# A change to a kernel

A Trainium2 kernel in raw Bass. Each change is traced through the code before it is run; then its result is given, and at the end why.

## The inputs

From the reference program:

~~~python
kernel_name = 'mk_cond_seq_d1_seqx_r4_7206e9'
~~~

The reference program's inputs, by name, type and shape:

~~~text
x: float32 [16, 256, 256]
cond_1024: float32 [16, 256]
L0_cond_W_ada: float32 [256, 256]
L0_cond_b_ada: float32 [256]
L0_cond_ln1_g: float32 [256]
L0_cond_ln1_b: float32 [256]
L0_cond_Wqkv: float32 [3072, 256]
L0_cond_qn_g: float32 [64]
L0_cond_qn_b: float32 [64]
L0_cond_kn_g: float32 [64]
L0_cond_kn_b: float32 [64]
L0_cond_Wout: float32 [256, 1024]
L0_cond_mlp_g: float32 [256]
L0_cond_mlp_b: float32 [256]
L0_cond_Wgate: float32 [8, 256]
L0_cond_fc1s: float32 [8, 1024, 256]
L0_cond_b1s: float32 [8, 1024]
L0_cond_fc2s: float32 [8, 256, 1024]
L0_cond_b2s: float32 [8, 256]
~~~

## The kernel

This version passes the check below. Parts that the changes do not touch are left out, as marked.

~~~python
import numpy as np
import concourse.bass as bass
from concourse import mybir
from contextlib import ExitStack
F32 = mybir.dt.float32
F32R = mybir.dt.float32r
BF16 = mybir.dt.bfloat16
I32 = mybir.dt.int32
U32 = mybir.dt.uint32
ALU = mybir.AluOpType
ACT = mybir.ActivationFunctionType
AX = mybir.AxisListType
P = 128
B, N, D = 16, 256, 256
H, HD = 16, 64
# ... lines 16 to 18 left out
EPS = 1e-5
TT = N // P
DC = D // P
HC = DD // P
UNITS = H // 2
GU = UNITS // 2
# ... lines 25 to 33 left out
FIRST_LOOPED, LAST_LOOPED = 2, B - 3
# ... lines 35 to 39 left out
def batch_slots(b):
    cur, nxt, prv = 0 <= b < B, b + 1 < B, 1 <= b <= B
# ... lines 42 to 46 left out
    if nxt:
        out += [(1, 2, "xT", "act")]
    return sorted(out)
def make_counts():
# ... lines 51 to 55 left out
    for b in range(-1, B + 1):
        cur, nxt, prv = 0 <= b < B, b + 1 < B, 1 <= b <= B
        for hp, pos, name, who in batch_slots(b):
            key = (hp, pos)
            hit("slot", b, key)
# ... lines 61 to 65 left out
            if name in ("q", "k"):
                hit("chunk", b, key)
        for hp, live in ((0, cur or b < 0), (4, nxt or prv)):
            if live:
                hit("newton", b, hp)
        for kind, live in (("x_loaded", nxt), ("xr_loaded", cur), ("tok_stored", prv)):
# ... lines 72 to 79 left out
COUNTS = make_counts()
def through(kind, b, key):
    if isinstance(b, int):
        return COUNTS[kind, b, key]
    first, second = COUNTS[kind, FIRST_LOOPED, key], COUNTS[kind, FIRST_LOOPED + 1, key]
    step = second - first
    assert COUNTS[kind, LAST_LOOPED, key] == first + step * (LAST_LOOPED - FIRST_LOOPED)
    return b * step + (first - step * FIRST_LOOPED)
# ... lines 88 to 94 left out
    who1, c1 = COUNTS["free", bi + 1, key]
    who0, c0 = COUNTS["free", bi - 1, key]
    assert who0 == who1 == who and c1 - count == count - c0
    return who, b * (c1 - count) + (count - (c1 - count) * bi)
def slot_bank(b, key):
# ... lines 100 to 105 stand in the diff
    return min(b + 2, B) if isinstance(b, int) else b + 2
def rows_before(b, hp):
    if hp == 0:
        return 0
    return b - 1
# ... lines 111 to 117 left out
def over_batches(eng, batch):
    batch(-1, cur=False, nxt=True, prv=False)
    batch(0, cur=True, nxt=True, prv=False)
    batch(1, cur=True, nxt=True, prv=True)
    with eng.Fori(FIRST_LOOPED, LAST_LOOPED + 1) as b:
        batch(b, cur=True, nxt=True, prv=True)
    batch(B - 2, cur=True, nxt=True, prv=True)
    batch(B - 1, cur=True, nxt=False, prv=True)
    batch(B, cur=False, nxt=False, prv=True)
def build(nc, x, condT, w_adaT, vecs, w_qk, w_vT, w_outT, w_gateT, experts, b2s, consts, out):
    ctx = ExitStack()
    with ctx:
# ... lines 130 to 134 left out
        def sem(name):
            return ctx.enter_context(nc.semaphore(name))
# ... lines 137 to 153 left out
        NH = 4 * GU * 2
        tok = sb("tok", [P, TT, D])
        xh2 = sb("xh2", [P, TT, D])
        var = sb("var", [P, NH + 4])
        log_var = sb("log_var", [P, NH + 4])
        guess = sb("guess", [P, NH + 4])
# ... lines 160 to 164 left out
        mv = sb("mv", [P, 4, 2])
# ... lines 166 to 179 left out
        xr_sb = sb("xr_sb", [P, TT, D])
# ... lines 181 to 188 left out
        ssum = sb("ssum", [P, NH])
        V = [sb(f"V{i}", [P, TT, GW]) for i in range(2)]
        qkT = [sb(f"qkT{i}", [P, 2 * N]) for i in range(2)]
        qk_hi = [sb(f"qk_hi{i}", [P, 2 * N], F32R) for i in range(2)]
        qk_lo = [sb(f"qk_lo{i}", [P, 2 * N], F32R) for i in range(2)]
        m = [sb(f"m{i}", [P, 2 * TT]) for i in range(2)]
        prob = [sb(f"prob{i}", [P, 2 * TT * N]) for i in range(2)]
        row_sum = [sb(f"row_sum{i}", [P, 2 * TT]) for i in range(2)]
        inverse = [sb(f"inverse{i}", [P, 2 * TT]) for i in range(2)]
        probT = sb("probT", [P, 2 * TT * N])
# ... lines 199 to 261 left out
        ch = [ps(f"ch{i}", [P, 512]) for i in range(2)]
        mx = ps("mx", [P, 1024])
        sc = ps("sc", [P, 1024])
# ... lines 265 to 273 left out
        xr_in = sem("xr_in")
# ... lines 275 to 283 left out
        wv_hi_ready = sem("wv_hi_ready")
        wqk_lo_ready = sem("wqk_lo_ready")
        wv_lo_ready = sem("wv_lo_ready")
        ones_ready = sem("ones_ready")
        qk_transposed = sem("qk_transposed")
# ... lines 289 to 294 stand in the diff
        normalised = sem("normalised")
        prob_transposed = sem("prob_transposed")
        probT_ready = sem("probT_ready")
        q_evacuated = sem("q_evacuated")
        q_vec_ready = sem("q_vec_ready")
        o_hi_ready = sem("o_hi_ready")
        lo_ready = sem("lo_ready")
        o_split = sem("o_split")
        wo_ready = sem("wo_ready")
        slot_filled = sem("slot_filled")
        act_read = sem("act_read")
        dve_read = sem("dve_read")
        chunk_summed = sem("chunk_summed")
        var_ready = sem("var_ready")
        log_var_done = sem("log_var_done")
        guess_ready = sem("guess_ready")
        rstd_ready = sem("rstd_ready")
        inverse_ready = sem("inverse_ready")
        hT_split = sem("hT_split")
        qn_ready = sem("qn_ready")
        qn_others_ready = sem("qn_others_ready")
# ... lines 316 to 319 left out
        free_sem = {"act": act_read, "dve": dve_read}
# ... lines 321 to 391 left out
        HALF = CAP // 2
# ... lines 393 to 445 left out
        def phase23_pool(pool, refine):
# ... lines 447 to 449 left out
            pool.wait_ge(row_out, B * 16)
            pool.wait_ge(tok_out, B * 16)
# ... lines 452 to 462 left out
            for e in range(E):
# ... lines 464 to 467 left out
                for k in range(KT):
                    pool.wait_ge(y_ready, e * KT + k + 1)
                    nc.gpsimd.indirect_dma_start(
# ... lines 471 to 473 left out
                        compute_op=ALU.add).then_inc(scattered, 16)
            pool.wait_ge(scattered, 16 * KT * E)
        def phase23_scalar(act, power_guess):
            power_guess(B - 1, 4, 1)
            act.wait_ge(logits_ready, 1)
            nc.scalar.activation(gates[:, :, :], gates[:, :, :], ACT.Exp).then_inc(exp_done, 1)
            def split_w1(pair, par):
                act.wait_ge(fc_in[par], (pair + 1) * 16)
                nc.scalar.activation(flat(w1_hi), raw_w(par)[0], ACT.Copy).then_inc(w1_hi_ready, 1)
            def split_w2(par):
                nc.scalar.activation(flat(w2_hi[par]), raw_w(par)[1], ACT.Copy).then_inc(w2_hi_ready, 1)
            def tokens(e):
# ... lines 486 to 490 left out
                for dst in (gT_hi, gT):
                    for c in range(DC):
                        ins = nc.scalar.activation(dst[:, c, :], mx[:, c * CAP:(c + 1) * CAP], ACT.Identity,
                                                   bias=vec[:, MLP_B + c:MLP_B + c + 1], scale=vec[:, MLP_G + c:MLP_G + c + 1])
# ... lines 495 to 498 left out
            for h in range(2):
                half = slice(h * HALF, (h + 1) * HALF)
                act.wait_ge(first_transposed, h + 1)
                nc.scalar.activation(gT[:, 0, half], first_tokens[h][0], ACT.Identity,
                                     bias=vec[:, MLP_B:MLP_B + 1], scale=vec[:, MLP_G:MLP_G + 1]).then_inc(first_full, 1)
                act.wait_ge(first_full, h + 1)
                nc.scalar.activation(gT_hi[:, 0, half], gT[:, 0, half], ACT.Copy).then_inc(first_hi_ready, 1)
            act.wait_ge(b1_in, 16)
            def expert(e, pair, par):
                for hc in range(HC):
# ... lines 509 to 512 left out
                    nc.scalar.activation(yT[:, hc % 2, :], fc1_bank(e, hc), ACT.Gelu_apprx_tanh, bias=b1).then_inc(gelu_done, 1)
# ... lines 514 to 518 left out
        def phase23_tensor(pe):
# ... lines 520 to 558 left out
            def expert(e, pair, par):
                pe.wait_ge(w1_hi_ready, e + 1)
                w_lo_wait(pe, 1, e)
                first = isinstance(e, int) and e == 0
                if first:
                    for h in range(2):
                        half = slice(h * HALF, (h + 1) * HALF)
# ... lines 566 to 576 left out
                for hc in range(4 if first else 0, HC):
                    pe.wait_ge(gelu_done, hc - 3 if first and hc < 6 else e * HC + hc - 1)
# ... lines 579 to 602 left out
        def phase23_vector(dve, chain, last_rows):
            V_ = nc.vector
            thr_i = kept[:, 3:4].bitcast(I32)
            dve.wait_ge(dve_read, 3 * B)
# ... lines 607 to 612 left out
            V_.tensor_tensor(gates[:, :, :], gates[:, :, :], top3, ALU.mult).then_inc(gates_ready, 1)
# ... lines 614 to 663 left out
            V_.tensor_tensor(rank[:, :, :], rank_a[:, :, :], above[:, :, :], ALU.add).then_inc(rank_ready, 1)
# ... lines 665 to 700 left out
            for h in range(2):
                half = slice(h * HALF, (h + 1) * HALF)
                dve.wait_ge(first_transposed, h + 1)
                V_.tensor_scalar(gT[:, 1, half], first_tokens[h][1], vec[:, MLP_G + 1:MLP_G + 2], vec[:, MLP_B + 1:MLP_B + 2],
                                 ALU.mult, ALU.add).then_inc(first_other_full, 1)
                dve.wait_ge(first_other_full, h + 1)
                V_.tensor_copy(gT_hi[:, 1, half], gT[:, 1, half]).then_inc(first_other_hi, 1)
# ... lines 708 to 710 left out
                V_.tensor_tensor(gT_lo[:, 0, half], gT[:, 0, half], gT_hi[:, 0, half].bitcast(F32), ALU.subtract).then_inc(first_lo_ready, 1)
            def expert(e, pair, par):
# ... lines 713 to 730 left out
                for k in range(KT):
# ... lines 732 to 736 left out
                    V_.tensor_tensor(ysum[:, k % 2, :], fc2_bank[k], b2, ALU.add).then_inc(fc2_read, 1)
                    dve.wait_ge(fc2_read, e * KT + k + 1)
                    V_.tensor_scalar(yout[par][:, k, :], ysum[:, k % 2, :], w, None, ALU.mult).then_inc(y_ready, 1)
            over_experts(dve, expert)
        def times_rstd(eng, par, c):
            r = rstd[par][:, c * 8:(c + 1) * 8].rearrange("p (h o) -> p h o", o=1).to_broadcast([P, 8, HD])
            return eng.tensor_tensor(qn[par][:, c, :].rearrange("p (h d) -> p h d", d=HD),
                                     raw[:, c, :].rearrange("p (h d) -> p h d", d=HD), r, ALU.mult)
        def sync_batch(sp):
            need = Need(sp)
            def batch(b, cur, nxt, prv):
# ... lines 748 to 756 left out
                if cur:
                    src = (x[bass.ds(b, 1)].rearrange("o (t p) d -> p (o t) d", p=P)
                           if not isinstance(b, int) else x[b].rearrange("(t p) d -> p t d", p=P))
                    sp.dma_start(xr_sb[:, :, :], src).then_inc(xr_in, 16)
# ... lines 761 to 781 left out
        def _(pool):
            need = Need(pool)
            def refine(b, hp, extra=0):
                count = through("newton", b, hp) + extra
                n = NH + 4
                dst, v, y, a = rstd[1 if hp == 0 else 0][:, 0:n], var[:, 0:n], guess[:, 0:n], na[:, 0:n]
                need(guess_ready, count)
                nc.gpsimd.tensor_tensor(a, y, y, ALU.mult).then_inc(pool_step, 1)
                need(pool_step, count * 3 - 2)
                nc.gpsimd.tensor_tensor(a, a, v, ALU.mult).then_inc(pool_step, 1)
                need(pool_step, count * 3 - 1)
                nc.gpsimd.tensor_tensor(a, three_halves[:, 0:n], a, ALU.subtract).then_inc(pool_step, 1)
                need(pool_step, count * 3)
                need(qn_ready, b * 2 + (0 if hp == 0 else 1))
                need(qn_others_ready, (b * 2 + (0 if hp == 0 else 1)) * 2)
                need(xh_ready, xh_before(b, hp))
                need(xh2_ready, rows_before(b, hp) + extra)
                nc.gpsimd.tensor_tensor(dst, a, y, ALU.mult).then_inc(rstd_ready, 1)
# ... lines 800 to 803 left out
            nc.gpsimd.tensor_tensor(centring[:, :], centring[:, :], ident, ALU.add).then_inc(centring_ready, 1)
            refine(-1, 0)
            for c in range(DC):
                pool.wait_ge(wv_hi_ready, c + 1)
                ins = nc.gpsimd.tensor_tensor(w_lo[:, c, 2 * H * HD:], raw_v(c), w_hi[:, c, 2 * H * HD:].bitcast(F32), ALU.subtract)
                ins.then_inc(wv_lo_ready, 1)
            def scale(b, hp, c):
                g = b * 2 + (1 if hp == 0 else 2)
                par = 1 if hp == 0 else 0
                need(rstd_ready, through("newton", b, hp))
                need(qk_transposed, (g - 1) * GU)
                times_rstd(nc.gpsimd, par, c).then_inc(qn_others_ready, 1)
            def batch(b, cur, nxt, prv):
# ... lines 817 to 823 stand in the diff
                        nc.gpsimd.tensor_tensor(pr, pr, r, ALU.mult).then_inc(normalised, 1)
# ... lines 825 to 842 stand in the diff
        def _(act):
            need = Need(act)
            def power_guess(b, hp, extra=0):
                count = through("newton", b, hp) + extra
                n = NH + 4
                need(var_ready, count)
                need(rstd_ready, count - 1)
                nc.scalar.activation(log_var[:, 0:n], var[:, 0:n], ACT.Ln, scale=2.0).then_inc(log_var_done, 1)
                need(log_var_done, count)
                nc.scalar.activation(guess[:, 0:n], log_var[:, 0:n], ACT.Exp, scale=-0.5).then_inc(guess_ready, 1)
            nc.scalar.preload_act_table_set("natural_log_exp_and_others")
            power_guess(-1, 0)
            act.wait_ge(cond_in, 48)
            nc.scalar.activation(sig[:, :, :], condT_sb[:, :, :], ACT.Exp, scale=-1.0).then_inc(cond_exp_done, 1)
            def weights_high(g, a):
                for c in range(DC):
                    act.wait_ge(w_centred, (2 * g + a) * DC + c + 1)
                    nc.scalar.activation(split_qk(w_hi, g, a, c), centred_qk(a, c), ACT.Copy).then_inc(wqk_hi_ready, 1)
            def value_weights_high():
                act.wait_ge(wv_in, DC * 16)
                for c in range(DC):
                    nc.scalar.activation(w_hi[:, c, 2 * H * HD:], raw_v(c), ACT.Copy).then_inc(wv_hi_ready, 1)
            def chunk(b, hp, pos):
                key = (hp, pos)
                bank = ch[slot_bank(b, key)]
                name, t = CHUNKS[key]
                g = group_of(b, hp)
                need(slot_filled, through("slot", b, key))
                if name != "v":
                    c = 2 * t + pos
                    need(qn_ready if c < 2 else qn_others_ready, g if c < 2 else 2 * g)
                    nc.scalar.activation(raw[:, c, :], bank[:, :], ACT.Copy)
                    need(chunk_summed, through("chunk", b, key) - 2)
                    nc.scalar.activation(sq[c % 2][:, :], bank[:, :], ACT.Square).then_inc(act_read, 1)
                else:
                    need(attended, (g - 1) * GU)
                    nc.scalar.activation(V[1 if hp in ODD_STEPS else 0][:, t, :], bank[:, :], ACT.Copy).then_inc(act_read, 1)
            def shifted_rows(b):
                need(slot_filled, through("slot", b, (1, 2)))
                need(bias1_ready, 1)
                need(hT_split, b + 1)
                bank = ch[slot_bank(b, (1, 2))]
                for c in range(DC):
                    bias = (bias1[:, c, b + 1:b + 2] if isinstance(b, int) else bias1[:, c, bass.ds(b + 1, 1)])
                    ins = nc.scalar.activation(hT[:, c, :], bank[:, c * N:(c + 1) * N], ACT.Identity,
                                               bias=bias, scale=vec[:, LN1_G + c:LN1_G + c + 1])
# ... lines 889 to 894 stand in the diff
                    ahead = (cur and nxt) or (cur and hp < UNITS - 1) or (nxt and hp == UNITS - 1)
                    live = (hp, 0) in CHUNKS and (cur if hp < 2 else nxt)
                    if ahead:
                        need(qk_transposed, u + 2)
                        need(lo_ready, u)
                        if entry:
                            need(q_vec_ready, 1)
                        nc.scalar.activation(qkT[par][:, 0:N], pq[:, 0:N], ACT.Identity,
                                             bias=q_vec[:, 1:2], scale=q_vec[:, 0:1]).then_inc(q_evacuated, 1)
                    if hp == 0 and cur:
                        chunk(b - 1, UNITS - 1, 1)
                    if hp in (1, 4, 5) and (cur if hp <= 2 else nxt):
                        chunk(b, hp - 1, 1)
                    if entry and hp == 1:
                        weights_high(0, 0)
                        shifted_rows(b)
                    if entry and hp == 2:
                        weights_high(0, 1)
# ... lines 913 to 918 stand in the diff
                    if live and not values:
                        chunk(b, hp, 0)
                    if hp == 6 and prv:
# ... lines 922 to 927 stand in the diff
                            need(slot_filled, through("slot", b - 1, (6, 2)))
                        if hp == 6 and prv:
                            need(slot_filled, through("slot", b, (2, 0)))
# ... lines 931 to 956 stand in the diff
        def _(dve):
            need = Need(dve)
            chain = Chain(dve, dve_step)
            nc.vector.memset(mv[:, :, :], 1.0)
            chain(nc.vector.memset(var[:, :], 1.0))
            for r in range(2):
                for c in range(2):
                    nc.vector.memset(centring[r * HD:(r + 1) * HD, c * HD:(c + 1) * HD], -1.0 / HD if r == c else 0.0).then_inc(centring_parts, 1)
            def silu_of_condition():
                dve.wait_ge(cond_exp_done, 1)
                chain(nc.vector.tensor_scalar(sig[:, :, :], sig[:, :, :], 1.0, None, ALU.add))
                chain(nc.vector.reciprocal(sig[:, :, :], sig[:, :, :]))
                nc.vector.tensor_tensor(silu[:, :, :], sig[:, :, :], condT_sb[:, :, :], ALU.mult).then_inc(silu_ready, 1)
# ... lines 970 to 972 left out
                nc.vector.tensor_scalar(q_vec[:, :], vec[:, GQ:GQ + 2], -HD ** -0.5, None, ALU.mult).then_inc(q_vec_ready, 1)
            def shift():
                dve.wait_ge(shift_done, 1)
                for c in range(DC):
                    ins = nc.vector.tensor_scalar(bias1[:, c, :], av[:, c * B:(c + 1) * B], vec[:, B_ADA + c:B_ADA + c + 1],
                                                  vec[:, LN1_B + c:LN1_B + c + 1], ALU.add, ALU.add)
# ... lines 979 to 984 left out
            def split_wout(pair):
                dve.wait_ge(wsmall_in, 32)
                nc.vector.tensor_copy(wo_hi[:, pair, :], wo_sb[:, pair, :]).then_inc(wo_ready, 1)
                dve.wait_ge(wo_ready, 2 * pair + 1)
                nc.vector.tensor_tensor(wo_lo[:, pair, :], wo_sb[:, pair, :], wo_hi[:, pair, :].bitcast(F32), ALU.subtract).then_inc(wo_ready, 1)
            def row_stats(rows, at):
                for t in range(TT):
# ... lines 992 to 996 left out
                for t in range(TT):
                    ins = nc.vector.bn_aggr(mv[:, at + t, :], bn[:, at + t, :])
                chain(ins)
            def token_rows(b):
                need(rstd_ready, through("newton", b, 4))
                need(row_out, (b - 1) * 16)
                for t in range(TT):
                    ins = nc.vector.tensor_scalar(xh2[:, t, :], tok[:, t, :], mv[:, 2 + t, 0:1],
                                                  rstd[0][:, NH + 2 + t:NH + 3 + t], ALU.subtract, ALU.mult)
                ins.then_inc(xh2_ready, 1)
            def normalise(b, hp):
                g = b * 2 + (1 if hp == 0 else 2)
                need(rstd_ready, through("newton", b, hp))
                need(qk_transposed, (g - 1) * GU)
# ... lines 1011 to 1016 stand in the diff
                nc.vector.tensor_tensor(hT_lo[:, :, :], hT[:, :, :], hT_hi[:, :, :].bitcast(F32), ALU.subtract).then_inc(hT_split, 1)
            def input_rows(factors):
                for t in range(TT):
                    ins = nc.vector.tensor_scalar(xh[:, t, :], x_sb[:, t, :], mv[:, t, 0:1],
                                                  factors[:, NH + t:NH + t + 1], ALU.subtract, ALU.mult)
                ins.then_inc(xh_ready, 1)
            def last_stats():
                row_stats(tok, 2)
                nc.vector.tensor_scalar(var[:, NH + 2:NH + 4], mv[:, 2:4, 1], 0.5, 0.5 * EPS, ALU.mult, ALU.add).then_inc(var_ready, 1)
            def last_rows():
                need(row_out, (B - 1) * 16)
                need(rstd_ready, through("newton", B - 1, 4) + 1)
                for t in range(TT):
                    ins = nc.vector.tensor_scalar(xh2[:, t, :], tok[:, t, :], mv[:, 2 + t, 0:1],
                                                  rstd[0][:, NH + 2 + t:NH + 3 + t], ALU.subtract, ALU.mult)
                ins.then_inc(xh2_ready, 1)
            def head_sums(b, hp, pos):
                name, t = CHUNKS[hp, pos]
                c = 2 * t + pos
                need(act_read, through("act", b, (hp, pos)))
                nc.vector.tensor_reduce(ssum[:, c * 8:(c + 1) * 8],
                                        sq[c % 2][:, :].rearrange("p (h d) -> p h d", d=HD), AX.X, ALU.add).then_inc(chunk_summed, 1)
            need(x_in, 16)
            row_stats(x_sb, 0)
# ... lines 1041 to 1046 stand in the diff
                    need(prob_ready, u)
                    need(normalised, u - 2)
                    nc.vector.reciprocal(inverse[(hp - 1) % 2][:, :], row_sum[(hp - 1) % 2][:, :]).then_inc(inverse_ready, 1)
            def flat_rows(t):
                return t[:, :, :].rearrange("p t d -> p (t d)")
            def batch(b, cur, nxt, prv):
                last_entry = isinstance(b, int) and b == B
                entry = isinstance(b, int) and b < 0
                for hp in range(UNITS):
                    u = b * UNITS + hp
                    if entry and hp == 2:
                        silu_of_condition()
                        low_parts(0, 0)
                        shift()
                        split_rows(b)
                        low_parts(0, 1)
# ... lines 1063 to 1076 stand in the diff
                        normalise(b, 4)
                    if hp in (1, 4, 5) and (cur if hp < 2 else nxt):
# ... lines 1079 to 1110 stand in the diff
                        need(o_hi_ready, u - 1)
                        pair = (hp - 2) % UNITS
                        nc.vector.tensor_tensor(o_lo[:, pair, :], av[:, 0:N], o_hi[:, pair, :].bitcast(F32), ALU.subtract).then_inc(o_split, 1)
                    if hp in (0, 3, 4, 7) and (cur if hp < 2 else nxt):
                        head_sums(b, hp, 0)
# ... lines 1116 to 1118 left out
                    if hp == 4 and prv:
                        need(dve_read, through("dve", b, (2, 0)))
                        if last_entry:
# ... lines 1122 to 1124 left out
                    if hp == 6 and prv:
                        need(slot_filled, through("slot", b, (6, 1)))
                        dst = (logit[:, (b - 1) * TT:b * TT, :].rearrange("p t e -> p (t e)") if isinstance(b, int)
                               else logit[:, :, :].rearrange("p t e -> p (t e)")[:, bass.ds((b - 1) * TT * E, TT * E)])
                        nc.vector.tensor_copy(dst, ch[slot_bank(b, (6, 1))][:, 0:TT * E]).then_inc(dve_read, 1)
                    if hp == 6 and has_second(b):
                        need(rstd_ready, through("newton", b, 4))
                        if cur:
                            need(slot_filled, through("slot", b, (1, 2)))
                        else:
# ... lines 1135 to 1145 stand in the diff
                if not isinstance(b, int):
                    chain.base = (b - FIRST_LOOPED) * per
                batch(b, cur, nxt, prv)
                if not isinstance(b, int):
                    assert chain.n - before == per, chain.n - before
# ... lines 1151 to 1154 left out
        def _(pe):
# ... lines 1156 to 1168 left out
            for mc in range(DC):
                for c in range(DC):
                    ins = nc.tensor.matmul(av[:, mc * B:(mc + 1) * B], wada_sb[:, c, mc * P:(mc + 1) * P], silu[:, c, :],
# ... lines 1172 to 1174 left out
            def take_bank(b, key):
                free = bank_free(b, key)
                if free:
                    need(free_sem[free[0]], free[1])
                return ch[slot_bank(b, key)]
            def chunk(b, hp, pos):
                bank = take_bank(b, (hp, pos))
# ... lines 1182 to 1193 left out
                col = "qkv".index(name) * H * HD + (GW if hp in ODD_STEPS else 0)
# ... lines 1195 to 1197 left out
                ins.then_inc(slot_filled, 1)
            def scores(u, par):
                need(lo_ready, u + 1)
                need(prob_ready, u)
                for it in range(TT):
                    for q_part, k_part in ((qk_lo, qk_hi), (qk_hi, qk_lo), (qk_hi, qk_hi)):
                        for hh in range(2):
                            rows = slice(hh * HD, (hh + 1) * HD)
                            at = (hh * TT + it) * N
                            ins = nc.tensor.matmul(sc[:, at:at + N], q_part[par][rows, it * P:(it + 1) * P], k_part[par][rows, N:2 * N],
                                                   start=(q_part is qk_lo), stop=(q_part is qk_hi and k_part is qk_hi))
                ins.then_inc(scored, 1)
            def project(bank, pairs, last):
                for pair in pairs:
                    for t in range(TT):
                        ins = three_passes(bank[:, t * D:(t + 1) * D], o_hi[:, pair, t * P:(t + 1) * P], o_lo[:, pair, t * P:(t + 1) * P],
                                           wo_hi[:, pair, :], wo_lo[:, pair, :], pair % GU == 0 and t == 0, pair % GU == GU - 1 and t == TT - 1)
                if last:
                    ins.then_inc(slot_filled, 1)
            def transposed(bank, rows):
                for c in range(DC):
                    for t in range(TT):
# ... lines 1220 to 1225 stand in the diff
                    if isinstance(b, int) and b < 0 and hp == 2:
                        centre_weights(0, 1)
                    if isinstance(b, int) and b < 0 and hp == 5:
                        centre_weights(1, 0)
                        centre_weights(1, 1)
                    live = (hp, 0) in CHUNKS and (cur if hp < 2 else nxt)
                    behind = (cur and hp > 1) or (hp < 2 and prv)
# ... lines 1233 to 1238 stand in the diff
                                for it in range(TT):
                                    at = (hh * TT + it) * N + jt * P
                                    to = (hh * TT + jt) * N + it * P
                                    ins = nc.tensor.transpose(mx[:, to:to + P], pr[:, at:at + P], ident)
                        ins.then_inc(prob_transposed, 1)
                    if ahead:
                        gpar, i = ((hp + 1) // GU) % 2, (hp + 1) % GU
                        need(qn_ready, b * 2 + (hp + 1) // GU + 1)
                        need(qn_others_ready, 2 * (b * 2 + (hp + 1) // GU + 1))
                        need(qk_evacuated, u + 1)
                        for c, at in ((0, 0), (2, 1), (1, 2), (3, 3)):
                            ins = nc.tensor.transpose(pq[:, at * P:(at + 1) * P], qn[gpar][:, c, i * P:(i + 1) * P], ident)
                        ins.then_inc(qk_transposed, 1)
                    if live:
                        chunk(b, hp, 0)
                    if hp == 6 and prv:
# ... lines 1255 to 1261 stand in the diff
                            need(wo_ready, 2 * UNITS)
                        project(second, (4, 5), False)
                    if hp == 6 and cur:
                        first = take_bank(b, (6, 2))
                        need(o_split, u - 4)
                        if isinstance(b, int) and b == 0:
                            need(wo_ready, UNITS)
                        project(first, (0, 1), False)
                    filled = nxt or hp < 3
                    if cur and not filled:
# ... lines 1272 to 1277 stand in the diff
                        if i == 0:
                            need(act_read, through("act", b, (1, 1)) if hp == 6 else through("act", b, (0, 0)) - 1)
                        for jt in range(TT):
                            for hh in range(2):
                                at = (hh * TT + jt) * N
                                ins = nc.tensor.matmul(av[hh * HD:(hh + 1) * HD, 0:N], V[gpar][:, jt, i * P + hh * HD:i * P + (hh + 1) * HD],
                                                       probT[:, at:at + N], start=(jt == 0), stop=(jt == TT - 1))
                        ins.then_inc(attended, 1)
                    if cur and filled:
                        scores(u, hp % 2)
                    if live:
                        chunk(b, hp, 1)
                    if hp == 1 and nxt:
                        bank = take_bank(b, (1, 2))
                        need(xh_ready, b + 2)
                        transposed(bank, xh)
                    if hp == 6 and prv:
                        bank = ch[slot_bank(b, (6, 1))]
                        need(act_read, through("act", b, (6, 0)))
                        for t in range(TT):
                            for c in range(DC):
                                ins = nc.tensor.matmul(bank[:, t * E:(t + 1) * E], tokT[:, c, t * P:(t + 1) * P], wg_sb[:, c, :],
                                                       start=(c == 0), stop=(c == DC - 1))
# ... lines 1301 to 1307 stand in the diff
            over_batches(pe, batch)
            phase23_tensor(pe)
def kernel(**inputs):
    import concourse.bacc as bacc
    from concourse.bass_utils import run_bass_kernel_spmd
# ... lines 1313 to 1320 left out
    w_qk = np.ascontiguousarray(a["Wqkv"][:2 * H * HD].reshape(2, 2, GU, P, D).transpose(1, 0, 3, 2, 4)).reshape(4, P, GU * D)
# ... lines 1322 to 1329 left out
    arrays = {
# ... lines 1331 to 1335 left out
        "w_vT": by_partition(a["Wqkv"][2 * H * HD:].T),
# ... lines 1337 to 1344 left out
    out = nc.dram_tensor("out", (B, N, D), F32, kind="ExternalOutput").ap()
# ... lines 1346 to 1348 left out
~~~

## The check

Each version is built for the chip and then run in the instruction-level simulator with its race detector on. The run must end, and the outputs must be finite and agree with the reference within bounds. A version can fail by a data race, a semaphore race, a deadlock, NaN or inf, wrong values, a read of memory that it has not written, or a refusal by the build. The simulator fills memory that was never written with NaN and refuses most reads of bytes that still belong to an earlier tile.

## Change 1, to the kernel above

~~~diff
--- before.py
+++ after.py
@@ -100,6 +100,8 @@
     return COUNTS["bank", b if isinstance(b, int) else FIRST_LOOPED, key]
 def has_second(b):
     return not isinstance(b, int) or b + 2 < B
+def last_unit(b, hp):
+    return isinstance(b, int) and b == B - 1 and hp == UNITS - 1
 def xh_before(b, hp):
     if hp == 0:
         return 0
@@ -289,6 +291,8 @@
         qk_evacuated = sem("qk_evacuated")
         hi_ready = sem("hi_ready")
         max_ready = sem("max_ready")
+        first_max_ready = sem("first_max_ready")
+        probT_other_ready = sem("probT_other_ready")
         scored = sem("scored")
         prob_ready = sem("prob_ready")
         attended = sem("attended")
@@ -817,7 +821,7 @@
                 for hp in range(UNITS):
                     u = b * UNITS + hp
                     par = (hp + 1) % 2
-                    if (cur and hp > 0) or (hp == 0 and prv):
+                    if (cur and hp > 0) or (hp == 0 and prv and cur):
                         need(inverse_ready, u)
                         pr = prob[(hp - 1) % 2][:, :].rearrange("p (g n) -> p g n", n=N)
                         r = inverse[(hp - 1) % 2][:, :].rearrange("p (g o) -> p g o", o=1).to_broadcast([P, 2 * TT, N])
@@ -825,18 +829,21 @@
                     if hp == 1 and cur:
                         refine(b, 0)
                         scale(b, 0, 2)
-                    if hp == 5 and (nxt or prv) and not (isinstance(b, int) and b == B):
+                    entry = isinstance(b, int) and b < 0
+                    if hp == 5 and nxt:
                         refine(b, 4)
-                    if hp == 5 and nxt:
+                    if hp == 5 and nxt and not entry:
                         scale(b, 4, 2)
                     if hp == 2 and cur:
                         scale(b, 0, 3)
-                    if hp == (5 if isinstance(b, int) and b < 0 else 6) and nxt:
+                    if hp == 6 and nxt and not entry:
                         scale(b, 4, 3)
                     if (cur and nxt) or (cur and hp < UNITS - 1) or (nxt and hp == UNITS - 1):
                         need(hi_ready, u + 2)
                         need(scored, u)
                         nc.gpsimd.tensor_tensor(qk_lo[par][:, :], qkT[par][:, :], qk_hi[par][:, :].bitcast(F32), ALU.subtract).then_inc(lo_ready, 1)
+                    if hp == 5 and cur and not nxt:
+                        refine(b, 4)
             over_batches(pool, batch)
             phase23_pool(pool, refine)
         @block.scalar
@@ -889,6 +896,28 @@
                 ins.then_inc(act_read, 1)
             def batch(b, cur, nxt, prv):
                 entry = isinstance(b, int) and b < 0
+                drain = isinstance(b, int) and b == B
+                def split_high(u, par):
+                    need(qk_evacuated, u + 2)
+                    need(scored, u)
+                    nc.scalar.activation(qk_hi[par][:, :], qkT[par][:, :], ACT.Copy).then_inc(hi_ready, 1)
+                def other_transposed(u):
+                    need(prob_transposed, u - 1)
+                    need(attended, u - 2)
+                    nc.scalar.activation(probT[:, 512:1024], mx[:, 512:1024], ACT.Copy).then_inc(probT_other_ready, 1)
+                def exponentials(u, hp, first):
+                    if last_unit(b, hp) and first == 0:
+                        need(first_max_ready, 1)
+                    else:
+                        need(max_ready, u + 1)
+                    if first == 0:
+                        need(prob_transposed, u - 1)
+                        need(inverse_ready, u - 1)
+                    for g in range(first, first + TT):
+                        ins = nc.scalar.activation(prob[hp % 2][:, g * N:(g + 1) * N], sc[:, g * N:(g + 1) * N], ACT.Exp,
+                                                   bias=m[hp % 2][:, g:g + 1], scale=-1.0, accum_out=row_sum[hp % 2][:, g:g + 1])
+                    if first > 0:
+                        ins.then_inc(prob_ready, 1)
                 for hp in range(UNITS):
                     u = b * UNITS + hp
                     par = (hp + 1) % 2
@@ -913,6 +942,8 @@
                         value_weights_high()
                     if entry and hp == 5:
                         weights_high(1, 0)
+                        power_guess(b, 4)
+                        weights_high(1, 1)
                     if hp == 2 and nxt and not entry:
                         shifted_rows(b)
                     values = hp in (1, 5)
@@ -922,6 +953,13 @@
                         need(slot_filled, through("slot", b, (6, 0)))
                         nc.scalar.activation(tokT[:, :, :].rearrange("p c n -> p (c n)"),
                                              ch[slot_bank(b, (6, 0))][:, :], ACT.Copy).then_inc(act_read, 1)
+                    tail = cur and not nxt
+                    if tail and hp > 1 and ahead:
+                        split_high(u, par)
+                    if drain and hp < 2:
+                        other_transposed(u)
+                    if tail and hp == UNITS - 1:
+                        exponentials(u, hp, 0)
                     if (cur and hp > 1) or (hp < 2 and prv):
                         need(attended, u - 1)
                         if hp == 2 and prv:
@@ -931,26 +969,20 @@
                         nc.scalar.activation(o_hi[:, (hp - 2) % UNITS, :], av[:, 0:N], ACT.Copy).then_inc(o_hi_ready, 1)
                     if live and values:
                         chunk(b, hp, 0)
-                    if ahead:
-                        need(qk_evacuated, u + 2)
-                        need(scored, u)
-                        nc.scalar.activation(qk_hi[par][:, :], qkT[par][:, :], ACT.Copy).then_inc(hi_ready, 1)
+                    if ahead and not (tail and hp > 1):
+                        split_high(u, par)
                     if hp == 1 and cur:
                         power_guess(b, 0)
-                    if hp == 5 and (nxt or prv) and not (isinstance(b, int) and b == B):
+                    if hp == 5 and nxt and not entry:
                         power_guess(b, 4)
-                    if entry and hp == 5:
-                        weights_high(1, 1)
                     if live and values:
                         chunk(b, hp, 1)
+                    if cur and not (tail and hp == UNITS - 1):
+                        exponentials(u, hp, 0)
                     if cur:
-                        need(max_ready, u + 1)
-                        need(prob_transposed, u - 1)
-                        need(inverse_ready, u - 1)
-                        for g in range(2 * TT):
-                            ins = nc.scalar.activation(prob[hp % 2][:, g * N:(g + 1) * N], sc[:, g * N:(g + 1) * N], ACT.Exp,
-                                                       bias=m[hp % 2][:, g:g + 1], scale=-1.0, accum_out=row_sum[hp % 2][:, g:g + 1])
-                        ins.then_inc(prob_ready, 1)
+                        exponentials(u, hp, TT)
+                    if tail and hp == 5:
+                        power_guess(b, 4)
             over_batches(act, batch)
             phase23_scalar(act, power_guess)
         @block.vector
@@ -1011,6 +1043,13 @@
                 for c in range(2):
                     ins = times_rstd(nc.vector, 1 if hp == 0 else 0, c)
                 ins.then_inc(qn_ready, 1)
+            def normalise_first():
+                need(rstd_ready, through("newton", -1, 4))
+                for c in range(2):
+                    ins = times_rstd(nc.vector, 0, c)
+                ins.then_inc(qn_ready, 1)
+                for c in range(2, 4):
+                    times_rstd(nc.vector, 0, c).then_inc(qn_others_ready, 1)
             def split_rows(b):
                 need(act_read, through("act", b, (1, 2)))
                 chain(nc.vector.tensor_copy(hT_hi[:, :, :], hT[:, :, :]))
@@ -1041,6 +1080,23 @@
             nc.vector.tensor_scalar(var[:, NH:NH + 2], mv[:, 0:2, 1], 0.5, 0.5 * EPS, ALU.mult, ALU.add).then_inc(var_ready, 1)
             need(rstd_ready, 1)
             input_rows(rstd[1])
+            def variances(b, hp):
+                need(rstd_ready, through("newton", b, hp - 1) - 1)
+                if hp == 5:
+                    ins = nc.vector.tensor_scalar(var[:, NH:NH + 4], mv[:, :, 1], 0.5, 0.5 * EPS, ALU.mult, ALU.add)
+                if hp == 1 or not isinstance(b, int) or b + 1 < B:
+                    need(chunk_summed, through("chunk", b, (hp - 1, 1)))
+                    ins = nc.vector.tensor_scalar(var[:, 0:NH], ssum[:, :], 0.5 / HD, 0.5 * EPS, ALU.mult, ALU.add)
+                ins.then_inc(var_ready, 1)
+            def first_projection(b):
+                need(slot_filled, through("slot", b, (6, 2)))
+                need(xr_in, (b + 1) * 16)
+                nc.vector.tensor_tensor(flat_rows(xr_sb), flat_rows(xr_sb), ch[slot_bank(b, (6, 2))][:, :], ALU.add).then_inc(dve_read, 1)
+            def last_probabilities(u):
+                need(inverse_ready, u)
+                for g in range(2 * TT):
+                    ins = nc.vector.tensor_scalar(prob[1][:, g * N:(g + 1) * N], prob[1][:, g * N:(g + 1) * N], inverse[1][:, g:g + 1], None, ALU.mult)
+                ins.then_inc(normalised, 1)
             def inverses(b, hp, cur, prv):
                 if (cur and hp > 0) or (hp == 0 and prv):
                     u = b * UNITS + hp
@@ -1063,14 +1119,24 @@
                     if (cur and hp > 1) or (hp < 2 and prv):
                         need(prob_transposed, u - 1)
                         need(attended, u - 2)
-                        nc.vector.tensor_copy(probT[:, :], mx[:, :]).then_inc(probT_ready, 1)
-                    rows_first = hp in (2, 6, 7)
+                        half = 512 if last_entry else 1024
+                        nc.vector.tensor_copy(probT[:, 0:half], mx[:, 0:half]).then_inc(probT_ready, 1)
+                    rows_first = (hp == 2 and prv) or (hp in (6, 7) and nxt)
+                    tail = cur and not nxt
                     if not rows_first:
                         inverses(b, hp, cur, prv)
                     if (cur and nxt) or (cur and hp < UNITS - 1) or (nxt and hp == UNITS - 1):
                         need(q_evacuated, u + 2)
                         nc.vector.tensor_scalar(qkT[(hp + 1) % 2][:, N:2 * N], pq[:, N:2 * N], vec[:, GK:GK + 1], vec[:, BK:BK + 1],
                                                 ALU.mult, ALU.add).then_inc(qk_evacuated, 1)
+                    if entry and hp == UNITS - 1:
+                        split_wout(0)
+                        split_wout(1)
+                    if last_entry and hp == 0:
+                        last_probabilities(u)
+                        first_projection(b - 1)
+                    if last_entry and hp == 1:
+                        token_rows(b - 1)
                     if hp == 2 and cur:
                         normalise(b, 0)
                     if hp == 6 and nxt and not entry:
@@ -1079,32 +1145,33 @@
                         head_sums(b, hp - 1, 1)
                     if hp == 0 and cur:
                         head_sums(b - 1, UNITS - 1, 1)
-                    if (hp == 1 and cur) or (hp == 5 and (nxt or prv) and not last_entry):
-                        need(rstd_ready, through("newton", b, hp - 1) - 1)
-                        if hp == 5:
-                            nc.vector.tensor_scalar(var[:, NH:NH + 4], mv[:, :, 1], 0.5, 0.5 * EPS, ALU.mult, ALU.add)
-                        if cur if hp == 1 else nxt:
-                            need(chunk_summed, through("chunk", b, (hp - 1, 1)))
-                        ins = nc.vector.tensor_scalar(var[:, 0:NH], ssum[:, :], 0.5 / HD, 0.5 * EPS, ALU.mult, ALU.add)
-                        ins.then_inc(var_ready, 1)
+                    if (hp == 1 and cur) or (hp == 5 and nxt):
+                        variances(b, hp)
                     if hp == 3 and prv:
                         need(slot_filled, through("slot", b, (2, 0)))
                         need(dve_read, through("dve", b - 1, (6, 2)))
                         need(tok_out, (b - 1) * 16)
                         need(xh2_ready, b - 1)
                         nc.vector.tensor_tensor(flat_rows(tok), flat_rows(xr_sb), ch[slot_bank(b, (2, 0))][:, :], ALU.add).then_inc(dve_read, 1)
-                    if hp == 7 and cur:
-                        need(slot_filled, through("slot", b, (6, 2)))
-                        need(xr_in, (b + 1) * 16)
-                        nc.vector.tensor_tensor(flat_rows(xr_sb), flat_rows(xr_sb), ch[slot_bank(b, (6, 2))][:, :], ALU.add).then_inc(dve_read, 1)
-                    if hp == 7 and prv and not last_entry:
+                    if hp == 7 and cur and nxt:
+                        first_projection(b)
+                    if hp == 7 and prv and nxt:
                         token_rows(b)
                     if rows_first:
                         inverses(b, hp, cur, prv)
+                    if isinstance(b, int) and b == 0 and hp > 2:
+                        split_wout(hp)
                     if cur:
                         need(scored, u + 1)
                         need(prob_ready, u - 1)
-                        nc.vector.tensor_reduce(m[hp % 2][:, :], sc[:, :].rearrange("p (g n) -> p g n", n=N), AX.X, ALU.min).then_inc(max_ready, 1)
+                        if last_unit(b, hp):
+                            for g, done in ((0, first_max_ready), (TT, max_ready)):
+                                nc.vector.tensor_reduce(m[hp % 2][:, g:g + TT], sc[:, g * N:(g + TT) * N].rearrange("p (g n) -> p g n", n=N),
+                                                        AX.X, ALU.min).then_inc(done, 1)
+                        else:
+                            nc.vector.tensor_reduce(m[hp % 2][:, :], sc[:, :].rearrange("p (g n) -> p g n", n=N), AX.X, ALU.min).then_inc(max_ready, 1)
+                    if tail and hp == 5:
+                        variances(b, hp)
                     if hp == 2 and nxt and not entry:
                         split_rows(b)
                     if (cur and hp > 1) or (hp < 2 and prv):
@@ -1135,11 +1202,11 @@
                             need(slot_filled, through("slot", -1, (1, 2)))
                         input_rows(rstd[0])
                     if entry and hp == 5:
-                        normalise(b, 4)
                         low_parts(1, 0)
+                        normalise_first()
                         low_parts(1, 1)
-                    if isinstance(b, int) and b == 0:
-                        split_wout(hp)
+                    if isinstance(b, int) and b == 0 and hp == 0:
+                        split_wout(2)
             per = 5
             def counted(b, cur, nxt, prv):
                 before = chain.n
@@ -1220,6 +1287,7 @@
                         ins = nc.tensor.transpose(bank[:, c * N + t * P:c * N + (t + 1) * P], rows[:, t, c * P:(c + 1) * P], ident)
                 ins.then_inc(slot_filled, 1)
             def batch(b, cur, nxt, prv):
+                drain = isinstance(b, int) and b == B
                 for hp in range(UNITS):
                     u = b * UNITS + hp
                     ahead = (cur and nxt) or (cur and hp < UNITS - 1) or (nxt and hp == UNITS - 1)
@@ -1233,6 +1301,8 @@
                     if behind:
                         need(normalised, u - 1)
                         need(probT_ready, u - 2)
+                        if drain and hp == 1:
+                            need(probT_other_ready, 1)
                         pr = prob[hp % 2]
                         for hh in range(2):
                             for jt in range(TT):
@@ -1255,7 +1325,16 @@
                         bank = take_bank(b, (6, 0))
                         need(dve_read, through("dve", b, (2, 0)))
                         transposed(bank, tok)
-                    if hp == 2 and prv:
+                    if drain and hp == 1:
+                        second = take_bank(b, (2, 0))
+                        need(o_split, u - 4)
+                        project(second, (4,), False)
+                    if drain and hp == 2:
+                        need(o_split, u - 4)
+                        project(second, (5,), False)
+                        need(o_split, u - 3)
+                        project(second, (6,), False)
+                    elif hp == 2 and prv:
                         second = take_bank(b, (2, 0))
                         need(o_split, u - 4)
                         if isinstance(b, int) and b == 1:
@@ -1272,6 +1351,8 @@
                         scores(u, hp % 2)
                     if behind:
                         need(probT_ready, u - 1)
+                        if drain:
+                            need(probT_other_ready, hp + 1)
                         need(o_split, u - 2)
                         i = (hp - 2) % GU
                         gpar = ((hp - 2) // GU) % 2
@@ -1301,7 +1382,7 @@
                         ins.then_inc(slot_filled, 1)
                     if hp == 2 and prv:
                         need(o_split, u - 2)
-                        project(second, (6, 7), True)
+                        project(second, (7,) if drain else (6, 7), True)
                     if hp == 6 and cur:
                         need(o_split, u - 2)
                         project(first, (2, 3), True)
~~~

### Trace

1. Inventory, in diff order.
- Helper `last_unit`: true at b=15, hp=7. New semaphores `first_max_ready`, `probT_other_ready`.
- Pool: drops the b=16, hp=0 multiply of `prob`; drops `scale(-1,4,2)` and `scale(-1,4,3)`; moves `refine(15,4)` after the `qk_lo` subtract.
- Act: `split_high` moves earlier for b=15, hp 2..6; `other_transposed` copies `mx[512:1024]` at b=16; `exponentials` comes in two halves; `power_guess` moves at b=-1 and b=15.
- DVE: `normalise_first`, `variances`, `first_projection`, `last_probabilities`; half `probT` copy at b=16; `rows_first` narrowed; `split_wout` spread; last minimum in two reductions; `token_rows(15)` at b=16, hp=1.
- PE: waits on `probT_other_ready`; pairs 4..7 of the last projection start at hp=1.

2. `normalised` now has two incrementing engines. Pool increments at u=1..127, 127 times. DVE adds one at u=128 through `last_probabilities`. Can DVE's increment stand in for Pool's 127th at PE's `need(normalised, 127)`? DVE at u=128 first runs `need(prob_transposed, u - 1)`, so 127. PE reaches 127 only after its own `need(normalised, u - 1)` = 127 at u=128. Pool's last increment therefore precedes DVE's, and PE's wait for 128 at hp=1 needs both.

3. Data of that move: unit 127 lies in `prob[1]`. `inverses` waits `prob_ready` 128 and increments `inverse_ready` to 128; `need(inverse_ready, u)` covers the same-engine pointer scalar read, which the Trainium skill's VectorE page says the drain does not protect. All operands are SBUF and the output is in place. PE reads `prob[hp % 2]` = `prob[1]` after `normalised` 128.

4. `qn_others_ready` also changes hands. DVE gives 1 and 2 at entry; Pool's next is `scale(0,0,2)`. Can Pool increment first? Pool at u=-1 waits `hi_ready` 1, which follows `qk_evacuated` 1, then PE's transposes, which waited `qn_others_ready` 2. Ordered. `raw` chunks 2 and 3 were read by DVE before those increments, and Act's next write of them waits 2g = 2 for g=1. `refine(0,4)`, which overwrites `rstd[0]`, waits `qn_ready` 1 and `qn_others_ready` 2.

5. Entry, hp=5, for a cycle. Act: chunk (4,1), `weights_high(1,0)`, `power_guess(-1,4)` (waits `var_ready` 2), `weights_high(1,1)`, chunk (5,0), chunk (5,1). DVE: `head_sums(-1,4,1)`, `variances(-1,5)` giving 2, `low_parts(1,0)`, `normalise_first` (waits `rstd_ready` 2), `low_parts(1,1)`. Pool: `refine(-1,4)` with `guess_ready` 2. Each wait points backwards. PE does both `centre_weights(1, ...)` before chunk (5,0), so Act reading weights first is compatible. The bodies of `low_parts` and `centre_weights` are left out.

6. Newton counts: (-1,0)=1, (-1,4)=2, (0,0)=3, ..., (15,0)=33, (15,4)=34, phase 2's extra 35. DVE: `variances(15,5)` occurs once, in the tail line, as `hp == 5 and nxt` is false there. It skips `var[:, 0:NH]`, which keeps finite values; `ins` is bound by the `hp == 5` branch. Middle trip b=7: both instructions, one increment, as before. For hp=1 only the second runs and binds `ins`. Act and Pool each do (15,4) once.

7. `split_high` early, b=15, hp=3, u=123: Act waits `qk_evacuated` 125 before evacuating `av`. DVE's step 123 before that evacuation waits `prob_transposed` 122, `attended` 121, `prob_ready` 123, `normalised` 121 and `q_evacuated` 125. None needs `o_hi_ready` of step 123. `need(scored, 123)` is PE's step 122, earlier. At hp=6 `rows_first` is now false; `prob_ready` 126 is Act's step 125. No cycle.

8. Last unit, u=127. DVE reduces `sc[0:512]`, then `sc[512:1024]`: PSUM banks 0 and 1 of `sc`. Act's first half reads bank 0 after `first_max_ready` 1 while DVE may read bank 1. The PSUM page's collision rule is per bank and quadrant, so these are disjoint. `m` columns 0:2 and 2:4 are disjoint too. The second half waits `max_ready` 128: 127 whole reductions plus one. Act takes the first half before `need(attended, 126)`; PE's `scores` for unfilled hp=7 precedes attention, and needs `lo_ready` 128 from Pool step 126 and `prob_ready` 127. It can proceed. Only the second half increments `prob_ready`.

9. `probT` halves at b=16. u=128: DVE copies `mx[0:512]` and Act `mx[512:1024]`, each after `prob_transposed` 127 and `attended` 126: separate banks, separate SBUF columns. PE attention waits `probT_ready` 127 and `probT_other_ready` 1. At u=129, before overwriting `mx`, PE waits 127 and 1; attention then waits 128 and 2. Act's second copy waits `attended` 127, so the earlier read of `probT` is over.

10. Last projection. `o_split` for unit k reaches k+1. hp=1: u-4 = 125, pair 4 is unit 124: exact. hp=2: 126 for pair 5, 127 for pair 6, and u-2 = 128 for pair 7. `start` is set only at pair 4, t=0; `stop` at pair 7, t=1. `second` stays bound between trips, and PE writes nothing else in that bank between. `take_bank` at hp=1 may wait for the gate copy of b=15 (`dve_read` 45); DVE does that at b=15, hp=6, before `last_probabilities`, whose `normalised` 128 PE already awaits. No cycle.

11. `first_projection(15)` keeps the order of `dve_read`: (6,2) of 15, then (2,0), (6,1) of 16, total 48 = `3 * B`. `tok` is added at b=16, hp=3 with `need(xh2_ready, 15)`: 14 from b=1..14, one from `token_rows(15)` at hp=1. `mv[2:4]` is rewritten at hp=4, later. Phase 2's `refine` waits `xh2_ready` 14+1 before replacing `rstd[0]`. Could the sync queue block `row_out` 224 or `xr_in` 256? Those lines are left out; nothing printed makes row 14's store or load 15 depend on row 15.

12. `split_wout`: order 0,1 (entry), 2 (b=0, hp=0 end), 3..7. Its inner wait 2*pair+1 matches every position. PE at b=0, hp=6 needs 8, reached at hp=3. At entry it reads `wo_sb` after `wsmall_in` 32, but whether those bytes share storage is not printed.

13. Narrowed `rows_first`: b=0, hp=2 now inverts before the K evacuation, waiting `prob_ready` 2 from Act's step 1. b=15, hp=7 waits `prob_ready` 127 and `normalised` 125, both earlier steps.

14. Weighing: no fault was found. The riskiest new access is Act's copy of `mx[:, 512:1024]` beside DVE's copy, closed by `need(probT_other_ready, hp + 1)` and the hp=1 wait before the transposes. Residual risk lies in the unprinted sync lines and aliases. The forecast is that this version would pass.

Verdict before the run: it passes the check (chance of passing: 85 in 100).

### Result

The version passed the check. It also gave the right result on a Trainium2 chip.

## Why change 1 passed

A near version deadlocked:

~~~text
DeadlockException: Deadlock detected!
simulate(): machine quiescent with 33 timeline(s) still parked — deadlock:
  core 0 I-128: parked on SemWait { wait: SyncWait { sync_type: semaphore, id: 145, ant_name: Some("dve_read"), wait_mode: sem_ge_imm, wait_value: Some(47), wait_reg: None }, receive_overhead_ns: 0 }
  core 0 I-1986: parked on SemWait { wait: SyncWait { sync_type: semaphore, id: 143, ant_name: Some("slot_filled"), wait_mode: sem_ge_imm, wait_value: Some(271), wait_reg: None }, receive_overhead_ns: 8 }
[cut]
~~~

From that version to this one:

~~~diff
--- before.py
+++ after.py
@@ -1331,7 +1331,7 @@
                         project(second, (4,), False)
                     if drain and hp == 2:
+                        need(o_split, u - 4)
+                        project(second, (5,), False)
                         need(o_split, u - 3)
-                        project(second, (5,), False)
-                        need(o_split, u - 1)
                         project(second, (6,), False)
                     elif hp == 2 and prv:
~~~

The easiest place to break was the split last projection in PE's drain. `o_split` is incremented once per unit, under `(cur and hp > 1) or (hp < 2 and prv)`, so u runs from 2 to 129 and the total is 128. At b=16, hp=2, u=130. This version waits `need(o_split, u - 4)` = 126 before pair 5, `need(o_split, u - 3)` = 127 before pair 6, and `need(o_split, u - 2)` = 128 before `(7,)`. Unit k finishes at k+1, and pairs 5, 6 and 7 are units 125, 126 and 127, so each wait is exact and reachable.

The near version put `need(o_split, u - 1)` = 129 before pair 6. No increment reaches 129, so PE parks and never issues pair 7, which carries the `slot_filled` increment. The printed message shows other waiters: of 272 `slot_filled` increments (17 slots for each of 16 entries), the last three are (2,0), (6,0) and (6,1) of b=16, so that projection is 270, and 271 is the transpose of `tok` that Act awaits at hp=6 and that PE would issue after it. `dve_read` 47 is the addition into `tok` that would follow the projection (46 after `first_projection(15)`, 48 in all), likely awaited by a token store. PE's own wait lies in the cut part.

The deciding rule, that a wait must not exceed the increments ever made, comes from the code. The near version on a chip: not run.

The trace in hindsight. Step 10 decided it: it recounted 125, 126, 127 and 128 against units 124 to 127; the near version had 127 in place of 126 (late but reachable) and 129 in place of 127 (never reached). It did not say that 128 is the final total. Step 14 ranked the halved `probT` copy as riskiest, while the near fault lay in step 10's waits. Steps 5, 11 and 12 rested partly on left-out bodies, the sync queue and the storage of `wo_sb`; step 10 left `take_bank` at "may wait". The pass settles those doubts for the simulator, and the correct chip result supports it for the chip run made.

To carry over. When an accumulation is split into earlier pieces in a drain batch, compute each piece's semaphore wait from its own unit, and compare the largest wait with the total number of increments the producer ever makes.
